# Attention epilogue: reciprocal of the denominator split into column quarters, and the epilogue steps of all engines rescheduled over the units of the next block

A Trainium2 kernel in raw Bass, reviewed for correctness before it was run.

## The reference

~~~python
import numpy as np
import jax
import jax.numpy as jnp
def _softmax(x, axis=-1):
    return jax.nn.softmax(x, axis=axis)
def _gelu(x):
    return jax.nn.gelu(x, approximate=True)
def _silu(x):
    return jax.nn.silu(x)
def _sigmoid(x):
    return jax.nn.sigmoid(x)
def _layernorm(x, axis=-1, eps=1e-05):
    m = jnp.mean(x, axis=axis, keepdims=True)
    v = jnp.var(x, axis=axis, keepdims=True)
    return (x - m) / jnp.sqrt(v + eps)
def _scatter_add(tgt, idx, src, axis=0):
    return tgt.at[idx].add(src)
def _segment_sum(src, seg, n):
    return jax.ops.segment_sum(src, seg, n)
kernel_name = 'mk_adj_preln_d2_adj_r2_79a6ce'
def setup_inputs(seed: int=0):
    np.random.seed(seed)
    _w = jnp.asarray
    def _rec_inputs():
        import jax
        import jax.numpy as jnp
        _gk = jax.random.key(seed)
        x = -0.000929 + 1 * jax.random.normal(jax.random.fold_in(_gk, 1), (4096, 128), jnp.float32)
        _w = (1.0 + jnp.arange(4096, dtype=jnp.float32)) ** (-0.5)
        _w = _w / _w.mean()
        _pij = jnp.clip(0.000488281 * _w[:, None] * _w[None, :], 0.0, 1.0)
        _a = jax.random.uniform(jax.random.fold_in(_gk, 2), (4096, 4096)) < _pij
        _af = _a.astype(jnp.float32)
        adj = _af
        return (x, adj)
    x, adj = _rec_inputs()
    def _L0_gnn_setup():
        import jax, jax.numpy as jnp
        import numpy as np
        N_BLOCKS = 16
        BLOCK = 256
        N = N_BLOCKS * BLOCK
        E = 128
        LAYER_NUM = 2
        NEG = -9000000000000000.0
        def _build_adj():
            filter_num = [BLOCK] * N_BLOCKS
            adj = np.zeros((N, N), dtype=np.float32)
            row = last = filter_num[0]
            for num in filter_num:
                adj[row:row + num, row - last:row] = 1.0
                row += num
                last = num
            np.fill_diagonal(adj, 0.0)
            return adj
        def _gat_layer(h, adj, W, b):
            n, e = h.shape
            att = jnp.matmul(h, h.T) / jnp.sqrt(jnp.asarray(e, h.dtype))
            A = jnp.where(adj > 0, att, jnp.asarray(NEG, h.dtype))
            A = jax.nn.softmax(A, axis=1)
            d = jnp.arange(n)
            A = A * 0.5
            A = A.at[d, d].add(0.5)
            nf1 = jnp.sum(adj[:, 0] != 0)
            mask = d < nf1
            A = jnp.where(mask[:, None], 0.0, A)
            A = A.at[d, d].set(jnp.where(mask, 1.0, A[d, d]))
            h_new = jnp.matmul(h, W.T) + b
            return jax.nn.relu(jnp.matmul(A, h_new))
        key = jax.random.key(seed)
        k_h, k_w0, k_w1 = jax.random.split(key, 3)
        h = jax.random.normal(k_h, (N, E), dtype=jnp.float32)
        adj = jnp.asarray(_build_adj())
        s = 1.0 / np.sqrt(E)
        W0 = jax.random.normal(k_w0, (E, E), dtype=jnp.float32) * s
        b0 = jnp.zeros((E,), dtype=jnp.float32)
        W1 = jax.random.normal(k_w1, (E, E), dtype=jnp.float32) * s
        b1 = jnp.zeros((E,), dtype=jnp.float32)
        return {'h': h, 'adj': adj, 'W0': W0, 'b0': b0, 'W1': W1, 'b1': b1}
    _L0_gnn_all = _L0_gnn_setup()
    _L0_gnn_in = {k: v for k, v in _L0_gnn_all.items() if k in ('W0', 'b0', 'W1', 'b1')}
    del _L0_gnn_all
    def _L1_gnn_setup():
        import jax, jax.numpy as jnp
        import numpy as np
        N = 4096
        D_IN = 128
        D_OUT = 128
        key = jax.random.key(seed)
        k1, k2, k3, k4 = jax.random.split(key, 4)
        x = jax.random.normal(k1, (N, D_IN), dtype=jnp.float32)
        adj = jax.random.uniform(k2, (N, N), dtype=jnp.float32)
        W = jax.random.normal(k3, (D_OUT, D_IN), dtype=jnp.float32) * (1.0 / np.sqrt(D_IN))
        b = jax.random.normal(k4, (D_OUT,), dtype=jnp.float32) * 0.01
        return {'x': x, 'adj': adj, 'W': W, 'b': b}
    _L1_gnn_all = _L1_gnn_setup()
    _L1_gnn_in = {k: v for k, v in _L1_gnn_all.items() if k in ('W', 'b')}
    del _L1_gnn_all
    return {'x': x, 'adj': adj, 'L0_gnn_W0': _L0_gnn_in['W0'], 'L0_gnn_b0': _L0_gnn_in['b0'], 'L0_gnn_W1': _L0_gnn_in['W1'], 'L0_gnn_b1': _L0_gnn_in['b1'], 'L1_gnn_W': _L1_gnn_in['W'], 'L1_gnn_b': _L1_gnn_in['b']}
def reference(x, adj, L0_gnn_W0, L0_gnn_b0, L0_gnn_W1, L0_gnn_b1, L1_gnn_W, L1_gnn_b):
    import jax
    import jax.numpy as jnp
    def _L0_gnn_ref(h, adj, W0, b0, W1, b1):
        import jax, jax.numpy as jnp
        import numpy as np
        N_BLOCKS = 16
        BLOCK = 256
        N = N_BLOCKS * BLOCK
        E = 128
        LAYER_NUM = 2
        NEG = -9000000000000000.0
        def _build_adj():
            filter_num = [BLOCK] * N_BLOCKS
            adj = np.zeros((N, N), dtype=np.float32)
            row = last = filter_num[0]
            for num in filter_num:
                adj[row:row + num, row - last:row] = 1.0
                row += num
                last = num
            np.fill_diagonal(adj, 0.0)
            return adj
        def _gat_layer(h, adj, W, b):
            n, e = h.shape
            att = jnp.matmul(h, h.T) / jnp.sqrt(jnp.asarray(e, h.dtype))
            A = jnp.where(adj > 0, att, jnp.asarray(NEG, h.dtype))
            A = jax.nn.softmax(A, axis=1)
            d = jnp.arange(n)
            A = A * 0.5
            A = A.at[d, d].add(0.5)
            nf1 = jnp.sum(adj[:, 0] != 0)
            mask = d < nf1
            A = jnp.where(mask[:, None], 0.0, A)
            A = A.at[d, d].set(jnp.where(mask, 1.0, A[d, d]))
            h_new = jnp.matmul(h, W.T) + b
            return jax.nn.relu(jnp.matmul(A, h_new))
        x = _gat_layer(h, adj, W0, b0)
        x = _gat_layer(x, adj, W1, b1)
        return x
    def _L1_gnn_ref(x, adj, W, b):
        import jax, jax.numpy as jnp
        import numpy as np
        N = 4096
        D_IN = 128
        D_OUT = 128
        a_hat = adj + jnp.eye(adj.shape[0], dtype=adj.dtype)
        d_inv_sqrt = jnp.sum(a_hat, axis=1) ** (-0.5)
        a_norm = a_hat * d_inv_sqrt[:, None] * d_inv_sqrt[None, :]
        out = a_norm @ x
        out = out @ W.T + b
        return out
    h = jnp.maximum(_layernorm(x, axis=-1), 0.0)
    x = x + _L0_gnn_ref(h, adj, L0_gnn_W0, L0_gnn_b0, L0_gnn_W1, L0_gnn_b1)
    h = jnp.maximum(_layernorm(x, axis=-1), 0.0)
    x = x + _L1_gnn_ref(h, adj, L1_gnn_W, L1_gnn_b)
    return x
_drawn_inputs = setup_inputs
def setup_inputs(seed=0):
    import zlib
    import numpy as np
    out = dict(_drawn_inputs(seed))
    spreads = {'L0_gnn_b0': (0.0, 0.1), 'L0_gnn_b1': (0.0, 0.1)}
    factors = {'L1_gnn_b': 6.759}
    for name, (base, spread) in spreads.items():
        noise = np.random.default_rng([zlib.crc32(name.encode()), seed]).standard_normal(out[name].shape)
        drawn = base * np.exp(spread * noise) if base else spread * noise
        out[name] = jnp.asarray(drawn.astype(out[name].dtype))
    for name, factor in factors.items():
        out[name] = (out[name] * factor).astype(out[name].dtype)
    return out
~~~

## The kernel before

This version passed the check below.

Parts that the change does not touch are left out, as marked.

~~~python
from contextlib import ExitStack
import concourse.bass as bass
from concourse import mybir
ALU = mybir.AluOpType
ACT = mybir.ActivationFunctionType
AX_X = mybir.AxisListType.X
F32 = mybir.dt.float32
F32R = mybir.dt.float32r
BF16 = mybir.dt.bfloat16
U8 = mybir.dt.uint8
U16 = mybir.dt.uint16
I32 = mybir.dt.int32
P = 128
EPS_LN = 1e-5
TINY = 2.0 ** -100
SAFE_SCORE = 60.0
def build(nc, x, adj, W0, b0, W1, b1, Wg, bg, out):
    N, E = x.shape
    assert E == P
    BW = 512
    NB = N // BW
    NJ = N // P
    UNITS = NJ // 2
    RT = BW // P
    CW = 512
    CPR = N // CW
    CHUNKS = RT * CPR
    PAIRS = 2
    AHEAD = 4
    SCALE = float(E) ** -0.5
    EPI = 5
    SLOTS = 4
    assert CHUNKS == 2 * UNITS and UNITS % PAIRS == 0 and NB % 2 == 0
    h1T_dram = nc.dram_tensor("h1T_scratch", [P, N], F32, kind="Internal").ap()
    x1_dram = nc.dram_tensor("x1_scratch", [N, E], F32, kind="Internal").ap()
    with ExitStack() as ctx:
        base = -(-nc.sbuf_base // 32) * 32
        at = {"next": base}
        SIZE = {F32: 4, F32R: 4, BF16: 2, U8: 1, U16: 2, I32: 4}
        def place(name, shape, dt, offset=None):
            n = SIZE[dt]
            for s in shape[1:]:
                n *= s
            n = -(-n // 32) * 32
            if offset is None:
                offset = at["next"]
                at["next"] += n
            return nc.alloc_sbuf_tensor_at(name, list(shape), dt, offset=offset), offset, offset + n
        adjT, adjT_at, _ = place("adjT", [P, NB, NJ, BW], U8)
        high, high_at, _ = place("high", [P, N], F32R)
        low, low_at, _ = place("low", [P, N], F32R)
        feat, feat_at, _ = place("feat", [P, NJ, P], F32)
        chunk, chunk_at, _ = place("chunk", [P, PAIRS, 2, CW], F32)
        prob, prob_at, _ = place("prob", [P, 2, 2, BW], F32)
        psumR, _, _ = place("prob_sum", [P, BW], F32)
        tA, _, _ = place("tA", [P, BW], F32)
        tB, _, _ = place("tB", [P, BW], F32)
        tC, _, _ = place("tC", [P, BW], F32)
        ident, _, _ = place("ident", [P, P], F32)
        ident_bf, _, _ = place("ident_bf", [P, P], BF16)
        WT_high, _, _ = place("WT_high", [P, 2, P], F32R)
# ... lines 62 to 111 left out
        def bank(name, shape):
            return ctx.enter_context(nc.psum_tensor(name, shape, F32))
        pS = bank("pS", [P, 2, 2, BW])
        pAcc = bank("pAcc", [P, 2, BW])
        pMisc = bank("pMisc", [P, BW])
        pT = ctx.enter_context(nc.psum_tensor("pT", [P, 4, 2, P], BF16))
        def sem(name):
            return ctx.enter_context(nc.semaphore(name))
# ... lines 120 to 140 left out
        sum_kept = [sem(f"sum_kept{k}") for k in range(2)]
        den_made = [sem(f"den_made{k}") for k in range(2)]
        epi_step = [sem(f"epi_step{k}") for k in range(2)]
        relu_done = [sem(f"relu_done{k}") for k in range(2)]
        stored = sem("stored")
        square_ready, norm_made, norm_read = sem("square_ready"), sem("norm_made"), sem("norm_read")
        h1_loaded = [sem(f"h1_loaded{k}") for k in range(4)]
        range_known, largest_known = sem("range_known"), sem("largest_known")
        scan_scores, masked, row_max_step = sem("scan_scores"), sem("masked"), sem("row_max_step")
        max_spread, shifted = sem("max_spread"), sem("shifted")
        x_block_loaded, x1_stored = sem("x_block_loaded"), sem("x1_stored")
        turned_back, x1_made, stats_made = sem("turned_back"), sem("x1_made"), sem("stats_made")
        stats_kept, mean_var_kept = sem("stats_kept"), sem("mean_var_kept")
        deg_step, deg_ready = sem("deg_step"), sem("deg_ready")
# ... lines 155 to 163 left out
        def is_int(v):
            return isinstance(v, int)
        def wait(eng, s, value):
            if is_int(value):
                if value > 0:
# ... lines 169 to 222 left out
        GROUPS = NJ // 4
        LN = 4
        LT = NJ // LN
# ... lines 226 to 229 left out
        PROJECT, FINISH = 7, 12
        BATCH = ((0, (NB - 1) * RT), ((NB - 1) * RT, NB * RT))
# ... lines 232 to 234 left out
        def _(sp):
            def load_unit(b, u):
                q, it = u // 2, 2 * (u % 2)
                if u >= PAIRS or not is_int(b):
                    wait(sp, chunk_turned, b * UNITS + u - PAIRS + 1)
                    wait(sp, chunk_summed, b * UNITS + u - PAIRS + 1)
                rows = adj[bass.ds(b * BW + it * P, 2 * P), q * CW:(q + 1) * CW]
                sp.dma_start(chunk[:, u % PAIRS, :, :], rows.rearrange("(c p) j -> p c j", p=P))\
# ... lines 243 to 250 left out
            for grp in range(GROUPS - 1):
                sp.wait_ge(stored, 16 * (grp + 1))
                if grp >= 4:
                    sp.wait_ge(low_ready, GROUPS + grp - 3)
# ... lines 255 to 257 left out
            def load_x(b):
                wait(sp, x1_stored, b * 16)
                wait(sp, stats_made, b)
                sp.dma_start(x_block[:, :, :], x[bass.ds(b * BW, BW), :].rearrange("(t p) d -> p t d", p=P))\
                    .then_inc(x_block_loaded, 16)
# ... lines 263 to 282 left out
            load_x1(NB - 1)
            def store_result(b, par):
                sp.wait_ge(res_ready, b + 1)
                sp.dma_start(out[bass.ds(b * BW, BW), :].rearrange("(t p) d -> p t d", p=P),
                             res[:, par, :, :]).then_inc(res_stored[par], 16)
            over_pairs(sp, store_result)
            for k in range(2):
                sp.wait_ge(res_stored[k], 16 * (NB // 2))
        @block.gpsimd
        def _(pool):
# ... lines 293 to 300 left out
            def add_self_loops(b):
                pool.wait_ge(prob_ready[1], (b + 1) * UNITS)
                wait(pool, self_loops, b)
                diags = [adjT[:, b, b * RT + t, t * P:(t + 1) * P] for t in range(RT)]
                for t in range(RT):
# ... lines 306 to 318 left out
            def guarded():
                for b in range(NB):
                    wait(pool, shifted, b * UNITS)
                    wait(pool, epi_step[1], b * EPI)
                    pool.wait_ge(row_max_step, (b + 1) * UNITS * 2)
                    nc.gpsimd.partition_all_reduce(max_all[:, :], row_max[:, :], P, bass.bass_isa.ReduceOp.max)\
# ... lines 325 to 335 left out
        def _(act):
            x_rows = x.rearrange("(t p) d -> p t d", p=P)
            for part_x in range(LN):
                tiles = slice(LT * part_x, LT * (part_x + 1))
                act.dma_start(x_in[:, tiles, :], x_rows[:, tiles, :]).then_inc(x_loaded[part_x], 16)
            for k, w in enumerate((W0, W1, Wg)):
# ... lines 342 to 348 left out
            def sum_unit(b, u):
                act.wait_ge(chunk_loaded[u % PAIRS], 16 * (b * (UNITS // PAIRS) + u // PAIRS + 1))
                wait(act, chunk_summed, b * UNITS + u)
                for c in range(2):
                    last = nc.scalar.activation(junk[:, c, :], chunk[:, u % PAIRS, c, :], ACT.Copy,
# ... lines 354 to 360 left out
            def x_root(part_x):
                act.wait_ge(var_ready, part_x + 1)
                tiles = slice(LT * part_x, LT * (part_x + 1))
                nc.scalar.activation(std[:, tiles], var_eps[:, tiles], ACT.Sqrt).then_inc(std_ready, 1)
            def high_of_x(grp):
# ... lines 366 to 371 left out
            for k in range(2):
                nc.scalar.activation(WT_high[:, k, :], pMisc[:, k * P:(k + 1) * P], ACT.Copy).then_inc(w_high_ready, 1)
            nc.scalar.activation(WgT[:, :], pMisc[:, 3 * P:4 * P], ACT.Copy).then_inc(w_high_ready, 1)
            x_root(1)
            high_of_x(0)
# ... lines 377 to 394 left out
            sum_unit(0, 3)
            def epi_own(L, b):
                act.wait_ge(own_made[L], b + 1)
                wait(act, epi_step[L], b * EPI)
                nc.scalar.activation(tB[:, :], pMisc[:, :], ACT.Copy).then_inc(own_kept[L], 1)
            def epi_relu(L, b):
                act.wait_ge(epi_step[L], b * EPI + EPI)
                nc.scalar.activation(tC[:, :], tA[:, :], ACT.Relu, bias=bias_col[:, L:L + 1]).then_inc(relu_done[L], 1)
                if L == 0:
                    act.wait_ge(relu_done[L], b + 1)
                    if not (is_int(b) and b == NB - 1):
                        act.dma_start(h1T_dram[:, bass.ds(b * BW, BW)], tC[:, :]).then_inc(stored, 16)
                    nc.scalar.activation(tA[:, :], tC[:, :], ACT.Square).then_inc(square_ready, 1)
            def attention(L):
                def body(b, par, has_prev, has_next):
                    for u in range(UNITS):
                        g = b * UNITS + u
                        act.wait_ge(scores_ready[L], g + 1)
                        if not (is_int(b) and b == 0 and u < 2):
                            wait(act, prob_used[L], g - 1)
                            wait(act, prob_added[L], g - 1)
                        nc.scalar.activation(prob[:, u % 2, :, :], pS[:, u % 2, :, :], ACT.Exp,
                                             scale=SCALE).then_inc(exp_ready[L], 1)
                        ahead = turned_unit(b, u, has_next)
                        if L == 0 and ahead:
                            if u % 2 == 0:
                                keep_unit(*ahead)
                            sum_unit(*ahead)
                        if has_prev and u == 1:
                            epi_own(L, b - 1)
                        if has_prev and u == 9:
                            epi_relu(L, b - 1)
                        if not has_next and u == UNITS - 1:
                            epi_own(L, b)
                over_blocks(act, body)
            act.wait_ge(bias_loaded, 48)
            attention(0)
            def high_of_h1(grp):
                if grp < GROUPS - 1:
                    act.wait_ge(h1_loaded[grp % 4], 16 * (grp // 4 + 1))
                    src = chunk[:, (grp // 2) % 2, grp % 2, :]
                else:
                    act.wait_ge(relu_done[0], NB)
                    src = tC[:, :]
                nc.scalar.activation(high[:, grp * BW:(grp + 1) * BW], src, ACT.Copy).then_inc(high_ready, 1)
            act.wait_ge(own_made[0], NB)
            act.wait_ge(prob_used[0], NB * UNITS)
            high_of_h1(0)
            high_of_h1(1)
            feat_copy(1, 0)
            epi_relu(0, NB - 1)
            high_of_h1(2)
            feat_copy(1, 1)
            for grp in range(3, GROUPS):
                high_of_h1(grp)
                feat_copy(1, grp - 1)
            feat_copy(1, GROUPS - 1)
            def guarded():
                def body(b, has_next):
                    for u in range(UNITS):
                        act.wait_ge(shifted, b * UNITS + u + 1)
# ... lines 456 to 469 left out
            def rows_and_high(grp):
                act.wait_ge(x1_loaded[grp], 16)
                act.wait_ge(scale_ready, 1 if grp < NB - 1 else 2)
                if grp >= 2:
                    act.wait_ge(z_low_ready, grp - 1)
# ... lines 475 to 479 left out
                act.wait_ge(z_made, grp + 1)
                tiles = slice(RT * grp, RT * (grp + 1))
                nc.scalar.activation(z_high[:, tiles, :], z[:, grp % 2, :, :], ACT.Copy)\
                    .then_inc(z_high_ready, 1)
            def widen(b, t):
# ... lines 485 to 488 left out
                nc.scalar.activation(adj_wide[:, t % SLOTS, :], adj_tile(b, t), ACT.Copy).then_inc(wide_by_act, 1)
            def keep_agg(b, par):
                act.wait_ge(adj_used, (b + 1) * NJ)
                wait(act, res_made, b)
                nc.scalar.activation(aggT[:, :], pAcc[:, par, :], ACT.Copy).then_inc(agg_kept, 1)
            roots(0)
            act.wait_ge(own_made[1], NB)
# ... lines 496 to 501 left out
            roots(1)
            def body(b, par):
                if is_int(b) and b == 0:
                    for grp in range(2, GROUPS):
# ... lines 506 to 509 left out
                for t in range(NJ):
                    if widened_by_act(b, t):
                        widen(b, t)
                    if t == 1:
                        keep_agg(b - 1, 1 - par)
            over_pairs(act, body)
            keep_agg(NB - 1, 1)
        @block.vector
        def _(dve):
# ... lines 519 to 523 left out
            def x_variances(part_x):
# ... lines 525 to 533 left out
                dve.wait_ge(x_means, part_x + 1)
                sl = slice(tiles[0], tiles[-1] + 1)
                nc.vector.tensor_scalar(var_eps[:, sl], mean_var[:, sl, 1], EPS_LN, None, ALU.add).then_inc(var_ready, 1)
            def x_normal(part_x):
                tiles = range(LT * part_x, LT * (part_x + 1))
                sl = slice(tiles[0], tiles[-1] + 1)
                dve.wait_ge(std_ready, part_x + 1)
                nc.vector.reciprocal(rstd[:, sl], std[:, sl]).then_inc(rstd_ready, 1)
                dve.wait_ge(rstd_ready, part_x + 1)
                for t in tiles:
# ... lines 544 to 546 left out
            def low_of_x(grp):
                cols = slice(grp * BW, (grp + 1) * BW)
                dve.wait_ge(high_ready, grp + 1)
                nc.vector.scalar_tensor_tensor(out=low[:, cols], in0=group_bank(grp), scalar=0.0,
                                               in1=high[:, cols].bitcast(F32), op0=ALU.max,
                                               op1=ALU.subtract).then_inc(low_ready, 1)
            x_variances(0)
            x_variances(1)
            x_normal(0)
            for k in range(2):
                dve.wait_ge(w_high_ready, 3)
                nc.vector.tensor_tensor(WT_low[:, k, :], pMisc[:, k * P:(k + 1) * P],
                                        WT_high[:, k, :].bitcast(F32), ALU.subtract).then_inc(w_low_ready, 1)
            x_normal(1)
            x_variances(2)
            low_of_x(0)
            low_of_x(1)
            x_normal(2)
            x_variances(3)
            low_of_x(2)
            low_of_x(3)
            x_normal(3)
            for grp in range(4, GROUPS):
                low_of_x(grp)
            keep_unit(0, 1)
            dve.wait_ge(col0_loaded, 16)
            nc.vector.tensor_scalar(col0_set[:, :], col0[:, :], 0.0, None, ALU.not_equal).then_inc(col0_step, 1)
            dve.wait_ge(col0_step, 1)
            nc.vector.tensor_reduce(col0_sum[:, :], col0_set[:, :], AX_X, ALU.add).then_inc(col0_counted, 1)
            dve.wait_ge(consts_ready, 4)
            nc.vector.tensor_copy(first_row_f[:, :], first_row[:, :]).then_inc(col0_step, 1)
            dve.wait_ge(col0_step, 2)
            dve.wait_ge(col0_total, 1)
            nc.vector.tensor_scalar(left_in_block[:, :], first_row_f[:, :], -1.0, pMisc[:, 2 * P:2 * P + 1],
                                    ALU.mult, ALU.add).then_inc(rows_ready, 1)
            dve.wait_ge(rows_ready, 1)
            keep_unit(0, 3)
            def epilogue(L, b, par, step):
                s = epi_step[L]
                if step == 0:
                    dve.wait_ge(den_made[L], b + 1)
                    if L == 0:
                        wait(dve, stored, b * 16)
                        wait(dve, square_ready, b)
                    else:
                        wait(dve, turned_back, b)
                    nc.vector.reciprocal(tC[:, :], pMisc[:, :]).then_inc(s, 1)
                elif step == 1:
                    dve.wait_ge(s, b * EPI + 1)
                    dve.wait_ge(prob_used[L], b * UNITS + UNITS)
                    if is_int(b) and b == 0:
                        dve.wait_ge(tiny_ready, L + 1)
                    nc.vector.scalar_tensor_tensor(out=tA[:, :], in0=pAcc[:, par, :], scalar=tiny_sum[:, L:L + 1],
                                                   in1=tC[:, :], op0=ALU.add, op1=ALU.mult).then_inc(s, 1)
                elif step == 2:
                    dve.wait_ge(s, b * EPI + 2)
                    dve.wait_ge(own_kept[L], b + 1)
                    nc.vector.tensor_tensor(tA[:, :], tA[:, :], tB[:, :], ALU.subtract).then_inc(s, 1)
                elif step == 3:
                    dve.wait_ge(s, b * EPI + 3)
                    left = left_in_block[:, b:b + 1] if is_int(b) else left_in_block[:, bass.ds(b, 1)]
                    nc.vector.scalar_tensor_tensor(out=tA[:, :], in0=row_in_block[:, :], scalar=left, in1=tA[:, :],
                                                   op0=ALU.is_ge, op1=ALU.mult).then_inc(s, 1)
                elif step == 4:
                    dve.wait_ge(s, b * EPI + 4)
                    nc.vector.scalar_tensor_tensor(out=tA[:, :], in0=tA[:, :], scalar=0.5, in1=tB[:, :],
                                                   op0=ALU.mult, op1=ALU.add).then_inc(s, 1)
            def epi_norm(b):
                dve.wait_ge(norm_made, b + 1)
                dst = norm_max[:, b:b + 1] if is_int(b) else norm_max[:, bass.ds(b, 1)]
                nc.vector.tensor_reduce(dst, pMisc[:, :], AX_X, ALU.max).then_inc(norm_read, 1)
            def tiny(L):
                dve.wait_ge(feat_summed, L + 1)
                nc.vector.tensor_scalar(tiny_sum[:, L:L + 1], pMisc[:, 0:1], TINY, None, ALU.mult).then_inc(tiny_ready, 1)
            def residual(b):
                dve.wait_ge(turned_back, b + 1)
                dve.wait_ge(x_block_loaded, 16 * (b + 1))
                nc.vector.tensor_tensor(x_block[:, :, :], x_block[:, :, :],
                                        pMisc[:, :].rearrange("p (t d) -> p t d", t=RT), ALU.add).then_inc(x1_made, 1)
            def statistics(b):
                dve.wait_ge(x1_made, b + 1)
                for t in range(RT):
                    last = nc.vector.bn_stats(stats2[:, t, :], x_block[:, t, :])
                last.then_inc(stats_made, 1)
                dve.wait_ge(stats_made, b + 1)
                nc.vector.tensor_copy(stats_all[:, bass.ds(b * RT, RT), :], stats2[:, :, :]).then_inc(stats_kept, 1)
            def means(blocks):
                dve.wait_ge(stats_kept, blocks[-1] + 1)
                for b in blocks:
                    for t in range(RT * b, RT * (b + 1)):
                        last = nc.vector.bn_aggr(mean_var2[:, t, :], stats_all[:, t, :])
                    last.then_inc(mean_var_kept, 1)
            def attention(L):
                def body(b, par, has_prev, has_next):
                    for u in range(UNITS):
                        if L == 0 and u % 2 == 0:
                            dve.wait_ge(kept_by_act, b * (UNITS // 2) + u // 2 + 1)
                            dve.wait_ge(kept_by_dve, b * (UNITS // 2) + u // 2 + 1)
                        g = b * UNITS + u
                        pr = prob[:, u % 2, :, :]
                        a = adj_unit(b, u)
                        dve.wait_ge(exp_ready[L], g + 1)
                        nc.vector.tensor_tensor(pr, pr, a, ALU.mult).then_inc(prob_ready[L], 1)
                        ahead = turned_unit(b, u, has_next)
                        if L == 0 and ahead and u % 2 == 1:
                            keep_unit(*ahead)
                        add_unit(L, b, u)
                        if not has_prev and u == 10:
                            tiny(L)
                        if has_prev and 4 <= u < 4 + EPI:
                            epilogue(L, b - 1, 1 - par, u - 4)
                        if has_prev and u == 12 and L == 0:
                            epi_norm(b - 1)
                        if has_prev and u == 12 and L == 1:
                            residual(b - 1)
                            statistics(b - 1)
                        if L == 1 and not has_next and u in (2, 3):
                            means(range(3 * u - 6, 3 * u - 3))
                        if L == 1 and not has_next and u == 13:
                            means(range(NB - 2, NB - 1))
                    keep_sum(L, b)
                over_blocks(dve, body)
            def add_unit(L, b, u):
                g = b * UNITS + u
                pr = prob[:, u % 2, :, :]
                dve.wait_ge(prob_ready[L], g + 1)
                if u == 0:
                    wait(dve, sum_kept[L], b)
                    nc.vector.tensor_scalar(psumR[:, :], pr[:, 0, :], (N // P) * TINY, None,
                                            ALU.add).then_inc(half_added[L], 1)
                else:
                    dve.wait_ge(prob_added[L], g)
                    nc.vector.tensor_tensor(psumR[:, :], psumR[:, :], pr[:, 0, :], ALU.add).then_inc(half_added[L], 1)
                dve.wait_ge(half_added[L], g + 1)
                nc.vector.tensor_tensor(psumR[:, :], psumR[:, :], pr[:, 1, :], ALU.add).then_inc(prob_added[L], 1)
            def keep_sum(L, b):
                dve.wait_ge(prob_added[L], b * UNITS + UNITS)
                if L == 0:
                    wait(dve, norm_made, b)
                else:
                    wait(dve, relu_done[L], b)
                nc.vector.tensor_copy(tA[:, :], psumR[:, :]).then_inc(sum_kept[L], 1)
            def guarded():
                def body(b, has_next):
                    if is_int(b) and b == 0:
                        tiny(1)
                    else:
                        dve.wait_ge(relu_done[1], b)
                        dve.wait_ge(prob_used[1], b * UNITS)
                    for u in range(UNITS):
                        g = b * UNITS + u
                        dve.wait_ge(scan_scores, g + 1)
                        wait(dve, row_max_step, 2 * g)
                        nc.vector.tensor_tensor(scan[:, :, :], pS[:, u % 2, :, :], adj_unit(b, u),
                                                ALU.mult).then_inc(masked, 1)
                        dve.wait_ge(masked, g + 1)
                        if u == 0:
                            wait(dve, max_spread, b)
                            nc.vector.tensor_copy(row_max[:, :], scan[:, 0, :]).then_inc(row_max_step, 1)
                        else:
                            nc.vector.tensor_tensor(row_max[:, :], row_max[:, :], scan[:, 0, :],
                                                    ALU.max).then_inc(row_max_step, 1)
# ... lines 709 to 729 left out
                    if has_next:
                        for step in range(EPI):
                            epilogue(1, b, 1, step)
                        residual(b)
                        statistics(b)
                    else:
                        means(range(NB - 1))
                one_by_one(dve, body)
            attention(0)
            def low_of_h1(grp):
                cols = slice(grp * BW, (grp + 1) * BW)
                src = chunk[:, (grp // 2) % 2, grp % 2, :] if grp < GROUPS - 1 else tC[:, :]
                dve.wait_ge(high_ready, GROUPS + grp + 1)
                nc.vector.tensor_tensor(low[:, cols], src, high[:, cols].bitcast(F32), ALU.subtract).then_inc(low_ready, 1)
            low_of_h1(0)
            low_of_h1(1)
            for step in range(EPI):
                epilogue(0, NB - 1, 1, step)
            for grp in range(2, 6):
                low_of_h1(grp)
# ... lines 750 to 768 left out
            def scales(batch):
                lo, hi = BATCH[batch]
                dve.wait_ge(std2_ready, batch + 1)
                if batch == 0:
                    nc.vector.reciprocal(dinv, droot).then_inc(deg_step, 1)
                nc.vector.reciprocal(var_eps2[:, lo:hi], std2[:, lo:hi]).then_inc(scale_step, 1)
                dve.wait_ge(deg_step, 2)
                dve.wait_ge(scale_step, 2 * batch + 1)
# ... lines 777 to 782 left out
            def low_of_z(grp):
                dve.wait_ge(z_high_ready, grp + 1)
                tiles = slice(RT * grp, RT * (grp + 1))
                nc.vector.tensor_tensor(z_low[:, tiles, :], z[:, grp % 2, :, :],
                                        z_high[:, tiles, :].bitcast(F32), ALU.subtract).then_inc(z_low_ready, 1)
# ... lines 788 to 795 left out
            for step in range(EPI):
                epilogue(1, NB - 1, 1, step)
            def body(b, par):
                first = is_int(b) and b == 0
                for t in range(NJ):
# ... lines 801 to 813 left out
                    if t == FINISH and not first:
                        finish(b - 1, 1 - par)
            def finish(b, par):
                dve.wait_ge(res_made, b + 1)
                dve.wait_ge(x1_biased, NB)
                if not (is_int(b) and b < 2):
                    dve.wait_ge(res_stored[par], (b - par) * 8)
                for t in range(RT):
                    row = b * RT + t
# ... lines 823 to 829 left out
        def _(pe):
            pe.wait_ge(consts_ready, 4)
            def turn_unit(b, u):
                pe.wait_ge(chunk_loaded[u % PAIRS], 16 * (b * (UNITS // PAIRS) + u // PAIRS + 1))
                if u % 2:
                    pe.wait_ge(kept_by_act, b * (UNITS // 2) + u // 2 + 1)
                else:
                    wait(pe, kept_by_dve, b * (UNITS // 2) + u // 2)
                for c in range(2):
                    upper = chunk[:, u % PAIRS, c, :].bitcast(BF16).rearrange("p (j two) -> p j two", two=2)[:, :, 1]
# ... lines 840 to 846 left out
            def make_feat(L, grp):
                pe.wait_ge(low_ready, L * GROUPS + grp + 1)
                ring = 2 if L == 0 else 4
                if grp >= ring:
                    pe.wait_ge(feat_ready, L * GROUPS + grp - ring + 1)
# ... lines 852 to 856 left out
            def sum_feat(L):
                if L == 0:
                    pe.wait_ge(rows_ready, 1)
                for t in range(NJ):
                    mm = nc.tensor.matmul(pMisc[:, 0:1], feat[:, t, :], ones[:, 0:1],
                                          start=(t == 0), stop=(t == NJ - 1))
                mm.then_inc(feat_summed, 1)
# ... lines 864 to 874 left out
            for k, at_col in enumerate((0, P, 3 * P)):
                nc.tensor.transpose(pMisc[:, at_col:at_col + P], w_in[:, k, :], ident[:, :]).then_inc(w_turned, 1)
            for grp in range(4):
                turn_h(grp)
# ... lines 879 to 889 left out
            pe.wait_ge(col0_counted, 1)
            nc.tensor.matmul(pMisc[:, 2 * P:2 * P + 1], ones[:, :], col0_sum[:, :], start=True, stop=True)\
                .then_inc(col0_total, 1)
            turn_unit(0, 2)
# ... lines 894 to 906 left out
            def own(L, b):
                if L == 0:
                    wait(pe, norm_read, b)
                else:
                    wait(pe, x1_made, b)
                if is_int(b) and b == 0:
                    pe.wait_ge(tiny_ready, L + 1)
                rows = bass.ds(b * BW, BW)
                product3(pMisc[:, :], WT_high[:, L, :], WT_low[:, L, :], high[:, rows], low[:, rows])\
                    .then_inc(own_made[L], 1)
            def denominator(L, b):
                pe.wait_ge(own_kept[L], b + 1)
                pe.wait_ge(sum_kept[L], b + 1)
                nc.tensor.matmul(pMisc[:, :], ones[:, :], tA[:, :], start=True, stop=True).then_inc(den_made[L], 1)
            def norms(b):
                pe.wait_ge(square_ready, b + 1)
                nc.tensor.matmul(pMisc[:, :], ones[:, :], tA[:, :], start=True, stop=True).then_inc(norm_made, 1)
            def turn_back(b):
                pe.wait_ge(relu_done[1], b + 1)
                for t in range(RT):
                    mm = nc.tensor.transpose(pMisc[:, t * P:(t + 1) * P], tC[:, t * P:(t + 1) * P], ident[:, :])
                mm.then_inc(turned_back, 1)
            def mix(L, b, par, u):
                pe.wait_ge(prob_ready[L], b * UNITS + u + 1)
                for h in range(2):
                    mm = nc.tensor.matmul(pAcc[:, par, :], feat[:, 2 * u + h, :], prob[:, u % 2, h, :],
                                          start=(u == 0 and h == 0), stop=(u == UNITS - 1 and h == 1))
                mm.then_inc(prob_used[L], 1)
            def attention(L):
                def body(b, par, has_prev, has_next):
                    for u in range(UNITS):
                        ahead = turned_unit(b, u, has_next)
                        if L == 0 and ahead:
                            turn_unit(*ahead)
                        if u < UNITS - 1:
                            scores(L, b, u + 1)
                        elif has_next:
                            scores(L, b + 1, 0)
                        if not has_prev and u == 8:
                            sum_feat(L)
                        if has_prev and u == 1:
                            own(L, b - 1)
                        if has_prev and u == 3:
                            denominator(L, b - 1)
                        if has_prev and u == 11:
                            norms(b - 1) if L == 0 else turn_back(b - 1)
                        if not has_next and u == 14:
                            own(L, b)
                        if u == 0 and not (is_int(b) and b < 2):
                            pe.wait_ge(epi_step[L], (b - 1) * EPI)
                        mix(L, b, par, u)
                scores(L, 0, 0)
                over_blocks(pe, body)
            def guarded():
                def body(b, has_next):
                    if is_int(b) and b == 0:
                        sum_feat(1)
                    for u in range(UNITS):
                        g = b * UNITS + u
                        if u < 2:
                            wait(pe, shifted, b * UNITS)
                        else:
                            pe.wait_ge(row_max_step, 2 * g - 2)
                        unit_scores(b, u).then_inc(scan_scores, 1)
                    pe.wait_ge(max_spread, b + 1)
                    for u in range(UNITS):
                        if u >= 2:
                            pe.wait_ge(shifted, b * UNITS + u - 1)
                        unit_scores(b, u).then_inc(scores_ready[1], 1)
                        if u >= 1:
                            if u == 1:
                                wait(pe, epi_step[1], b * EPI)
                            mix(1, b, 1, u - 1)
                    mix(1, b, 1, UNITS - 1)
                    own(1, b)
# ... lines 982 to 997 left out
            turn_back(NB - 1)
            def body(b, par):
                for t in range(NJ):
                    by_act, by_dve = widened_before(b, t)
                    if widened_by_act(b, t):
                        pe.wait_ge(wide_by_act, by_act + 1)
                    else:
                        pe.wait_ge(wide_by_dve, by_dve + 1)
                    if is_int(b) and b == 0 and t % 4 == 0:
                        pe.wait_ge(z_low_ready, t // 4 + 1)
                    if t == 0 and not (is_int(b) and b < 2):
                        pe.wait_ge(agg_kept, b - 1)
                    nc.tensor.matmul(pAcc[:, par, :], z_high[:, t, :], adj_wide[:, t % SLOTS, :], start=(t == 0), stop=False)
                    nc.tensor.matmul(pAcc[:, par, :], z_low[:, t, :], adj_wide[:, t % SLOTS, :], start=False,
                                     stop=(t == NJ - 1)).then_inc(adj_used, 1)
                    if t == PROJECT and not (is_int(b) and b == 0):
                        project(b - 1)
            def project(b):
                pe.wait_ge(agg_kept, b + 1)
                wait(pe, res_ready, b)
                pe.wait_ge(x1_made, NB)
                for t in range(RT):
                    mm = nc.tensor.matmul(pMisc[:, t * P:(t + 1) * P], aggT[:, t * P:(t + 1) * P], WgT[:, :],
                                          start=True, stop=True)
                mm.then_inc(res_made, 1)
            over_pairs(pe, body)
            project(NB - 1)
_INS = ['x', 'adj', 'L0_gnn_W0', 'L0_gnn_b0', 'L0_gnn_W1', 'L0_gnn_b1', 'L1_gnn_W', 'L1_gnn_b']
_OUTS = [((4096, 128), 'float32')]
def kernel(**inputs):
# ... lines 1028 to 1033 left out
    for name in _INS:
        a = _np.ascontiguousarray(inputs[name])
        arrays[f"in_{name}_dram"] = a
        args.append(nc.dram_tensor(f"in_{name}_dram", a.shape, _mybir.dt.from_np(a.dtype), kind="ExternalInput").ap())
    for i, (shape, dtype) in enumerate(_OUTS):
        dt = _mybir.dt.from_np(_np.dtype(dtype))
        args.append(nc.dram_tensor(f"out_{i}_dram", shape, dt, kind="ExternalOutput").ap())
# ... lines 1041 to 1044 left out
~~~

## The change

The change shortens the longest single VectorE instruction of the attention epilogue. The 512-column reciprocal of the softmax denominator becomes `INV = 4` pieces of 128 columns, one per unit, so VectorE returns sooner to the probability products that TensorE waits for. `EPI` grows to 8. The denominator matmul, the relu, the norms or turn-back, the norm reduction, the residual and the statistics move to units that fit the longer sequence.

~~~diff
--- before.py
+++ after.py
@@ -27,9 +27,10 @@
     CHUNKS = RT * CPR
     PAIRS = 2
     AHEAD = 4
     SCALE = float(E) ** -0.5
-    EPI = 5
+    INV = 4
+    EPI = INV + 4
     SLOTS = 4
     assert CHUNKS == 2 * UNITS and UNITS % PAIRS == 0 and NB % 2 == 0
     h1T_dram = nc.dram_tensor("h1T_scratch", [P, N], F32, kind="Internal").ap()
     x1_dram = nc.dram_tensor("x1_scratch", [N, E], F32, kind="Internal").ap()
@@ -421,9 +422,9 @@
                                 keep_unit(*ahead)
                             sum_unit(*ahead)
                         if has_prev and u == 1:
                             epi_own(L, b - 1)
-                        if has_prev and u == 9:
+                        if has_prev and u == 11:
                             epi_relu(L, b - 1)
                         if not has_next and u == UNITS - 1:
                             epi_own(L, b)
                 over_blocks(act, body)
@@ -582,34 +583,36 @@
             dve.wait_ge(rows_ready, 1)
             keep_unit(0, 3)
             def epilogue(L, b, par, step):
                 s = epi_step[L]
-                if step == 0:
-                    dve.wait_ge(den_made[L], b + 1)
-                    if L == 0:
-                        wait(dve, stored, b * 16)
-                        wait(dve, square_ready, b)
-                    else:
-                        wait(dve, turned_back, b)
-                    nc.vector.reciprocal(tC[:, :], pMisc[:, :]).then_inc(s, 1)
-                elif step == 1:
-                    dve.wait_ge(s, b * EPI + 1)
+                if step < INV:
+                    if step == 0:
+                        dve.wait_ge(den_made[L], b + 1)
+                        if L == 0:
+                            wait(dve, stored, b * 16)
+                            wait(dve, square_ready, b)
+                        else:
+                            wait(dve, turned_back, b)
+                    cols = slice(step * BW // INV, (step + 1) * BW // INV)
+                    nc.vector.reciprocal(tC[:, cols], pMisc[:, cols]).then_inc(s, 1)
+                elif step == INV:
+                    dve.wait_ge(s, b * EPI + INV)
                     dve.wait_ge(prob_used[L], b * UNITS + UNITS)
                     if is_int(b) and b == 0:
                         dve.wait_ge(tiny_ready, L + 1)
                     nc.vector.scalar_tensor_tensor(out=tA[:, :], in0=pAcc[:, par, :], scalar=tiny_sum[:, L:L + 1],
                                                    in1=tC[:, :], op0=ALU.add, op1=ALU.mult).then_inc(s, 1)
-                elif step == 2:
-                    dve.wait_ge(s, b * EPI + 2)
+                elif step == INV + 1:
+                    dve.wait_ge(s, b * EPI + INV + 1)
                     dve.wait_ge(own_kept[L], b + 1)
                     nc.vector.tensor_tensor(tA[:, :], tA[:, :], tB[:, :], ALU.subtract).then_inc(s, 1)
-                elif step == 3:
-                    dve.wait_ge(s, b * EPI + 3)
+                elif step == INV + 2:
+                    dve.wait_ge(s, b * EPI + INV + 2)
                     left = left_in_block[:, b:b + 1] if is_int(b) else left_in_block[:, bass.ds(b, 1)]
                     nc.vector.scalar_tensor_tensor(out=tA[:, :], in0=row_in_block[:, :], scalar=left, in1=tA[:, :],
                                                    op0=ALU.is_ge, op1=ALU.mult).then_inc(s, 1)
-                elif step == 4:
-                    dve.wait_ge(s, b * EPI + 4)
+                elif step == INV + 3:
+                    dve.wait_ge(s, b * EPI + INV + 3)
                     nc.vector.scalar_tensor_tensor(out=tA[:, :], in0=tA[:, :], scalar=0.5, in1=tB[:, :],
                                                    op0=ALU.mult, op1=ALU.add).then_inc(s, 1)
             def epi_norm(b):
                 dve.wait_ge(norm_made, b + 1)
@@ -652,14 +655,15 @@
                             keep_unit(*ahead)
                         add_unit(L, b, u)
                         if not has_prev and u == 10:
                             tiny(L)
-                        if has_prev and 4 <= u < 4 + EPI:
-                            epilogue(L, b - 1, 1 - par, u - 4)
-                        if has_prev and u == 12 and L == 0:
+                        if has_prev and 3 <= u < 3 + EPI:
+                            epilogue(L, b - 1, 1 - par, u - 3)
+                        if has_prev and u == 14 and L == 0:
                             epi_norm(b - 1)
-                        if has_prev and u == 12 and L == 1:
+                        if has_prev and u == 13 and L == 1:
                             residual(b - 1)
+                        if has_prev and u == 14 and L == 1:
                             statistics(b - 1)
                         if L == 1 and not has_next and u in (2, 3):
                             means(range(3 * u - 6, 3 * u - 3))
                         if L == 1 and not has_next and u == 13:
@@ -945,11 +949,11 @@
                         if not has_prev and u == 8:
                             sum_feat(L)
                         if has_prev and u == 1:
                             own(L, b - 1)
-                        if has_prev and u == 3:
+                        if has_prev and u == 2:
                             denominator(L, b - 1)
-                        if has_prev and u == 11:
+                        if has_prev and u == 12:
                             norms(b - 1) if L == 0 else turn_back(b - 1)
                         if not has_next and u == 14:
                             own(L, b)
                         if u == 0 and not (is_int(b) and b < 2):
~~~

## The check

The check is the build for the chip, then a run in the instruction-level simulator with its race detector on. The run must end, and the outputs must be finite and agree with the reference within bounds. The ways it can end:

A. it passes
B. a data race: two accesses to the same memory (SBUF, PSUM or DRAM) that nothing orders, a PSUM bank conflict among them
C. a semaphore race: a wait that different increments can meet, or an increment or clear that is not ordered with a wait and can change what the wait sees
D. deadlock or hang: instructions wait on each other for ever, whether the build finds the cycle, the simulator stops, or the run times out
E. NaN or inf turns up in an output or on the way
F. wrong values: finite, but they differ from the reference by more than the check allows
G. a read of memory that was never written or still holds another tile's data, or an access out of bounds
H. the build refuses the kernel: no space, an operand or instruction that the hardware rules do not allow, or a check of the builder such as low-precision accumulation
I. the chip stops the program with an error

## The review, before the run

**Reciprocal pieces.** `cols = slice(step * BW // INV, (step + 1) * BW // INV)` gives 0:128, 128:256, 256:384 and 384:512, which cover `tC` and `pMisc` exactly. Only step 0 waits on `den_made`, `stored`/`square_ready` or `turned_back`. Pieces 1 to 3 follow it on the same in-order queue, so those waits cover them too. The first reader of `tC` waits `b * EPI + INV`, which is all four pieces. Safe.

**`epi_step` counts.** There are eight increments per block, one per step, 64 per layer at most. The visible waits of ACT, PE and Pool use `EPI`, and the later steps wait `INV`, `INV + 1`, `INV + 2` and `INV + 3`. The `pAcc` reuse wait `(b - 1) * EPI` still means that all steps of block b-2 are done. Safe.

**`pMisc`.** The order is own, copy to `tB`, denominator, four reciprocals, norms or turn-back, then the DVE read. `denominator` at u=2 waits `own_kept` (ACT u=1) and `sum_kept` (end of the previous DVE body). `norms` waits `square_ready` and `turn_back` waits `relu_done`. Both follow the complete `epi_step`, so the bank is not rewritten under a reciprocal. Safe.

**`tA`, `tB`, `tC`.** `keep_sum` waits `norm_made` or `relu_done` before it overwrites `tA`. `epi_own` waits `b * EPI` before it overwrites `tB`. `tC` is guarded at step 0. Safe.

**Layer 0 order across engines.** The last epilogue step is at DVE u=10, relu at ACT u=11, norms at PE u=12 and `epi_norm` at DVE u=14. In the last block `own(0, 7)` at PE u=14 waits `norm_read >= 7`. DVE reaches that at u=14, needing Exp 14, whose scores PE issued at u=13. No cycle.

**Layer 1 order across engines.** `turn_back` is at PE u=12 and `residual` at DVE u=13. `own(1, 7)` at PE u=14 waits `x1_made >= 7`, which `residual(6)` supplies. Safe as far as this goes.

**Statistics against means: the least trusted place.** `statistics(b - 1)` moved from u=12 to u=14. Its consumer stayed where it was: `if L == 1 and not has_next and u == 13: means(range(NB - 2, NB - 1))`.

- With NB=8, the last body has b=7, so this call is `means([6])`.
- It begins with `dve.wait_ge(stats_kept, blocks[-1] + 1)`, which is `stats_kept >= 7`.
- `stats_kept` gets one increment per `statistics` call. When body 7 reaches u=13, `statistics(0)` to `statistics(5)` have run, so the value is 6.
- The seventh increment comes from `statistics(6)`, which VectorE issues at u=14, behind this wait in the same queue. No other visible code increments it.

VectorE therefore waits for an instruction that it can issue only after the wait. Before the change, u=12 came ahead of u=13 and the wait was met. The calls at u=2 and u=3 need 3 and 6 and are met.

The other engines then stop in turn. `mix(1, 7, 1, 14)` waits for a `prob_ready[1]` that never comes, and every later phase follows.

**Is this path taken?** The alternative is `guarded()`, which calls `means(range(NB - 1))` after its statistics and would not stick here. It is for scores above `SAFE_SCORE = 60`. After layer normalisation, weights scaled by 1/sqrt(128) and the half-and-half mix, squared row norms of h1 are of the order of tens. Times 1/sqrt(128), that is a few units, far below 60. The fast `attention(1)` runs.

**Numerics and shapes.** The reciprocal is elementwise, so splitting it changes no value. No new memory, dtype or operand form appears.

Chances: A 3%, B 1%, C 1%, D 93%, E 0.5%, F 0.5%, G 0.5%, H 0.5%, I 0%.

Forecast: D

## The result

The version deadlocked.

~~~text
DeadlockException: Deadlock detected!
simulate(): machine quiescent with 26 timeline(s) still parked — deadlock:
  core 0 I-11212: parked on DeviceAcquire { device: Engine { engine: PE, component: WAIT_STAGE }, role: OTHER, parts: DeviceParts { mask: 65535, mode: 0 } }
  core 0 I-11212: parked on SemWait { wait: SyncWait { sync_type: semaphore, id: 141, ant_name: Some("prob_ready1"), wait_mode: sem_ge_imm, wait_value: Some(127), wait_reg: None }, receive_overhead_ns: 29 }
  core 0 I-11213: parked on DeviceAcquire { device: Engine { engine: PE, component: WAIT_STAGE }, role: OTHER, parts: DeviceParts { mask: 65535, mode: 0 } }
  core 0 I-11215: parked on DeviceAcquire { device: Engine { engine: PE, component: WAIT_STAGE }, role: OTHER, parts: DeviceParts { mask: 65535, mode: 0 } }
  core 0 I-11216: parked on DeviceAcquire { device: Engine { engine: PE, component: WAIT_STAGE }, role: OTHER, parts: DeviceParts { mask: 65535, mode: 0 } }
  core 0 I-11217: parked on DeviceAcquire { device: Engine { engine: PE, component: WAIT_STAGE }, role: OTHER, parts: DeviceParts { mask: 65535, mode: 0 } }
  core 0 I-2943: parked on SemWait { wait: SyncWait { sync_type: semaphore, id: 184, ant_name: Some("var2_ready"), wait_mode: sem_ge_imm, wait_value: Some(1), wait_reg: None }, receive_overhead_ns: 4 }
  core 0 I-348: parked on SemWait { wait: SyncWait { sync_type: semaphore, id: 179, ant_name: Some("stats_made"), wait_mode: sem_ge_imm, wait_value: Some(7), wait_reg: None }, receive_overhead_ns: 0 }
  core 0 I-513: parked on SemWait { wait: SyncWait { sync_type: semaphore, id: 141, ant_name: Some("prob_ready1"), wait_mode: sem_ge_imm, wait_value: Some(128), wait_reg: None }, receive_overhead_ns: 8 }
  core 0 I-5753: parked on SemWait { wait: SyncWait { sync_type: semaphore, id: 180, ant_name: Some("stats_kept"), wait_mode: sem_ge_imm, wait_value: Some(7), wait_reg: None }, receive_overhead_ns: 7 }
  core 0 I-5754: parked on DeviceAcquire { device: Engine { engine: DVE, component: WAIT_STAGE }, role: OTHER, parts: DeviceParts { mask: 65535, mode: 0 } }
  core 0 I-5755: parked on DeviceAcquire { device: Engine { engine: DVE, component: WAIT_STAGE }, role: OTHER, parts: DeviceParts { mask: 65535, mode: 0 } }
  core 0 I-5756: parked on DeviceAcquire { device: Engine { engine: DVE, component: WAIT_STAGE }, role: OTHER, parts: DeviceParts { mask: 65535, mode: 0 } }
  core 0 I-5758: parked on DeviceAcquire { device: Engine { engine: DVE, component: WAIT_STAGE }, role: OTHER, parts: DeviceParts { mask: 65535, mode: 0 } }
[cut]
~~~

## The repair

A later version passed the same check. Against the failing version:

~~~diff
--- before.py
+++ after.py
@@ -660,19 +660,19 @@
                             epilogue(L, b - 1, 1 - par, u - 3)
                         if has_prev and u == 14 and L == 0:
                             epi_norm(b - 1)
                         if has_prev and u == 13 and L == 1:
                             residual(b - 1)
                         if has_prev and u == 14 and L == 1:
                             statistics(b - 1)
                         if L == 1 and not has_next and u in (2, 3):
                             means(range(3 * u - 6, 3 * u - 3))
-                        if L == 1 and not has_next and u == 13:
+                        if L == 1 and not has_next and u == 15:
                             means(range(NB - 2, NB - 1))
                     keep_sum(L, b)
                 over_blocks(dve, body)
             def add_unit(L, b, u):
                 g = b * UNITS + u
                 pr = prob[:, u % 2, :, :]
                 dve.wait_ge(prob_ready[L], g + 1)
                 if u == 0:
                     wait(dve, sum_kept[L], b)
~~~

## Why

**Sizes.** `N` is 4096, so `NB` is 8, `NJ` is 32 and `UNITS` is 16. In layer 1, block b-1's epilogue runs inside the body of block b, so block 6's statistics are made in body 7.

**The fault.** The change moved `statistics(b - 1)` from u=12 to `if has_prev and u == 14 and L == 1:`. The reader of its result was left at its old place:

`if L == 1 and not has_next and u == 13:`
`means(range(NB - 2, NB - 1))`

**The arithmetic.** Body 7 is the only body without `has_next`, so the call is `means([6])`. Its first line, `dve.wait_ge(stats_kept, blocks[-1] + 1)`, waits for 7. In the printed code `stats_kept` rises by one per call of `statistics`, through the copy into `stats_all`. Bodies 1 to 6 make the calls for blocks 0 to 5, so the semaphore stands at 6 when body 7 reaches u=13. The seventh increment belongs to `statistics(6)` at u=14.

**Who waits for whom.** Both sides are in VectorE's own queue. The wait comes first in code order, at u=13, and the instruction that would meet it comes one trip later. VectorE therefore waits for itself. Before the change, u=12 came ahead of u=13 and the value was already 7.

**The message.**
- `stats_kept` parked at 7 is the wait in `means([6])`. The parked DVE `WAIT_STAGE` entries fit the instructions behind it.
- VectorE had finished the products of u=0 to 13 of body 7, so `prob_ready[1]` is 7*16 + 14 = 126. PE parks at 127, which is 7*16 + 14 + 1, the wait of `mix(1, 7, par, 14)`.
- PE passed `own(1, 7)` earlier in the same trip. `residual(6)` ran at u=13 ahead of `means`, so `x1_made` was 7.
- The wait for `prob_ready1` at 128 matches `add_self_loops(7)` on Pool. The wait for `stats_made` at 7 matches `load_x(7)` on SP. Both are victims.
- The `var2_ready` wait is made in lines left out. It fits ACT having gone on to a later phase.

**Which path ran.** `guarded()` also calls `means` with a wait of 7, but only after seven calls of `statistics`. PE standing at 127 and the success of the repair both point to the fast `attention(1)`.

**The repair.** The only edited line moves the trigger of `means` from `u == 13` to `u == 15`. `statistics(6)` has then been issued at u=14, ahead of the wait in the same queue, so the count reaches 7. This cures the fault: the wait stays, it still orders `bn_aggr` behind the copy into `stats_all`, and it can now be met. `u == 14` should serve as well, since the `statistics` line stands above the `means` line within a trip (not run).

**What has nothing to do with it.** The four reciprocal pieces, `EPI = INV + 4`, and the moves of `denominator`, `epi_relu`, `norms`, `turn_back`, `epi_norm` and `residual` all remain in the version that passed.

**Not settled.** The message is cut, so the other parked entries are unknown. The engines of `I-348` and `I-513` are inferred from wait values.

## On a chip

The program would hang on a chip too: VectorE's queue is strict FIFO and the increment it waits for lies behind the wait, so the run would end in a timeout. This rests on the code and on two pages of the Trainium skill: "PSUM — Partial Sum Buffer", which states the strict FIFO order of VectorE's queue, and "Debugging Trainium Hangs", which names an unsatisfiable set of semaphore waits as a cause of hangs; no chip run is shown.

## The review in hindsight

The review was right about the case and the cause. The step that decided it was to set the moved producer against the consumer that had stayed behind: "`statistics(b - 1)` moved from u=12 to u=14. Its consumer stayed where it was". It then counted the semaphore at the trip in question, 6 against a wait of 7, and noted that the missing increment sat "behind this wait in the same queue".

The `stats_kept` wait at 7 is what the tool printed. The predicted stall of `mix(1, 7, 1, 14)` is the printed `prob_ready1` wait at 127.

It also asked whether the slow path was the one taken, and estimated the scores against `SAFE_SCORE`. The run agrees with that answer.

## What to carry to other kernels

When a change moves a step to a later trip of an unrolled schedule, list every wait on each semaphore that the step increments, and check that each wait that needs the moved increment can still be met; on the same queue it must come after the new place. Include calls made only in the first or last block, because they are easily left at their old trip numbers. If waiter and producer share one in-order engine queue, a wait placed ahead of the only increment that can meet it can never be met. Count the semaphore's value at the exact trip of the wait.
